# Level attention: summing the exponentials per level in pairs of steps, with the probability buffer, the sum evacuation and the output pieces rescheduled

A Trainium2 kernel in raw Bass, reviewed for correctness before it was run.

## The reference

~~~python
import numpy as np
import jax
import jax.numpy as jnp
def _softmax(x, axis=-1):
    return jax.nn.softmax(x, axis=axis)
def _gelu(x):
    return jax.nn.gelu(x, approximate=True)
def _silu(x):
    return jax.nn.silu(x)
def _sigmoid(x):
    return jax.nn.sigmoid(x)
def _layernorm(x, axis=-1, eps=1e-05):
    m = jnp.mean(x, axis=axis, keepdims=True)
    v = jnp.var(x, axis=axis, keepdims=True)
    return (x - m) / jnp.sqrt(v + eps)
def _scatter_add(tgt, idx, src, axis=0):
    return tgt.at[idx].add(src)
def _segment_sum(src, seg, n):
    return jax.ops.segment_sum(src, seg, n)
kernel_name = 'mk_lm_tower_d1_tok_ids1024_r4_4f51e9'
def setup_inputs(seed: int=0):
    np.random.seed(seed)
    _w = jnp.asarray
    def _rec_inputs():
        import jax
        import jax.numpy as jnp
        _rk = jax.random.key(seed)
        x = jax.random.randint(jax.random.fold_in(_rk, 1), (8, 256), 0, 200, jnp.int32)
        return x
    x = _rec_inputs()
    def _L0_tok_setup():
        import jax, jax.numpy as jnp
        import numpy as np
        NUM_LEVELS = 32
        SCALE = 0.15
        OPEN_TOKENS = jnp.array([40, 91, 123], dtype=jnp.int32)
        CLOSE_TOKENS = jnp.array([41, 93, 125], dtype=jnp.int32)
        def _compute_levels(token_ids, num_levels):
            is_open = (token_ids[..., None] == OPEN_TOKENS).any(-1)
            is_close = (token_ids[..., None] == CLOSE_TOKENS).any(-1)
            delta = is_open.astype(jnp.int32) - is_close.astype(jnp.int32)
            def step(lvl, d):
                lvl = jnp.clip(lvl + d, 0, num_levels - 1)
                return (lvl, lvl)
            init = jnp.zeros(token_ids.shape[0], dtype=jnp.int32)
            _, levels = jax.lax.scan(step, init, delta.T)
            return levels.T
        key = jax.random.key(seed)
        k1, k2 = jax.random.split(key)
        token_ids = jax.random.randint(k1, (8, 2048), 0, 200, dtype=jnp.int32)
        level_emb = jax.random.normal(k2, (NUM_LEVELS, 256), dtype=jnp.float32)
        return {'token_ids': token_ids, 'level_emb': level_emb}
    _L0_tok_all = _L0_tok_setup()
    _L0_tok_in = {k: v for k, v in _L0_tok_all.items() if k in ('level_emb',)}
    del _L0_tok_all
    def _L0_attn_setup():
        import jax, jax.numpy as jnp
        import numpy as np
        import math
        D_MODEL = 256
        NUM_HEADS = 16
        D_K = D_MODEL // NUM_HEADS
        MAX_LEN = 512
        B, S = (2, 256)
        key = jax.random.key(seed)
        ks = jax.random.split(key, 10)
        lin_scale = 1.0 / math.sqrt(D_MODEL)
        Wq = jax.random.uniform(ks[0], (D_MODEL, D_MODEL), jnp.float32, -lin_scale, lin_scale)
        Wk = jax.random.uniform(ks[1], (D_MODEL, D_MODEL), jnp.float32, -lin_scale, lin_scale)
        Wv = jax.random.uniform(ks[2], (D_MODEL, D_MODEL), jnp.float32, -lin_scale, lin_scale)
        Wo = jax.random.uniform(ks[3], (D_MODEL, D_MODEL), jnp.float32, -lin_scale, lin_scale)
        bq = jnp.zeros((D_MODEL,), jnp.float32)
        bk = jnp.zeros((D_MODEL,), jnp.float32)
        bv = jnp.zeros((D_MODEL,), jnp.float32)
        bo = jnp.zeros((D_MODEL,), jnp.float32)
        er_bound = math.sqrt(6.0 / (MAX_LEN + D_K))
        Er = jax.random.uniform(ks[4], (MAX_LEN, D_K), jnp.float32, -er_bound, er_bound)
        x = jax.random.normal(ks[5], (B, S, D_MODEL), jnp.float32)
        return {'x': x, 'Wq': Wq, 'bq': bq, 'Wk': Wk, 'bk': bk, 'Wv': Wv, 'bv': bv, 'Wo': Wo, 'bo': bo, 'Er': Er}
    _L0_attn_all = _L0_attn_setup()
    _L0_attn_in = {k: v for k, v in _L0_attn_all.items() if k in ('Wq', 'bq', 'Wk', 'bk', 'Wv', 'bv', 'Wo', 'bo', 'Er')}
    del _L0_attn_all
    def _L0_ffn_setup():
        import jax, jax.numpy as jnp
        import numpy as np
        D_MODEL = 256
        N_HEADS = 16
        D_HEAD = D_MODEL // N_HEADS
        N_EXPERTS = 8
        TOP_K = 2
        D_FF = 512
        EPS = 1e-06
        def rmsnorm(x, w):
            return x * jax.lax.rsqrt(jnp.mean(x * x, axis=-1, keepdims=True) + EPS) * w
        def swiglu(x, w_gate, w_up, w_down):
            return jax.nn.silu(x @ w_gate) * (x @ w_up) @ w_down
        key = jax.random.key(seed)
        ks = jax.random.split(key, 16)
        s = 0.02
        B, S = (2, 512)
        return {'X': jax.random.normal(ks[0], (B, S, D_MODEL), dtype=jnp.float32), 'norm1_w': jnp.ones((D_MODEL,), jnp.float32), 'norm2_w': jnp.ones((D_MODEL,), jnp.float32), 'wq': jax.random.normal(ks[1], (D_MODEL, D_MODEL), jnp.float32) * s, 'wk': jax.random.normal(ks[2], (D_MODEL, D_MODEL), jnp.float32) * s, 'wv': jax.random.normal(ks[3], (D_MODEL, D_MODEL), jnp.float32) * s, 'wo': jax.random.normal(ks[4], (D_MODEL, D_MODEL), jnp.float32) * s, 'router_w': jax.random.normal(ks[5], (D_MODEL, N_EXPERTS), jnp.float32) * s, 'sh_gate': jax.random.normal(ks[6], (D_MODEL, D_FF), jnp.float32) * s, 'sh_up': jax.random.normal(ks[7], (D_MODEL, D_FF), jnp.float32) * s, 'sh_down': jax.random.normal(ks[8], (D_FF, D_MODEL), jnp.float32) * s, 'e_gate': jax.random.normal(ks[9], (N_EXPERTS, D_MODEL, D_FF), jnp.float32) * s, 'e_up': jax.random.normal(ks[10], (N_EXPERTS, D_MODEL, D_FF), jnp.float32) * s, 'e_down': jax.random.normal(ks[11], (N_EXPERTS, D_FF, D_MODEL), jnp.float32) * s}
    _L0_ffn_all = _L0_ffn_setup()
    _L0_ffn_in = {k: v for k, v in _L0_ffn_all.items() if k in ('norm1_w', 'norm2_w', 'wq', 'wk', 'wv', 'wo', 'router_w', 'sh_gate', 'sh_up', 'sh_down', 'e_gate', 'e_up', 'e_down')}
    del _L0_ffn_all
    return {'x': x, 'L0_tok_level_emb': _L0_tok_in['level_emb'], 'L0_attn_Wq': _L0_attn_in['Wq'], 'L0_attn_bq': _L0_attn_in['bq'], 'L0_attn_Wk': _L0_attn_in['Wk'], 'L0_attn_bk': _L0_attn_in['bk'], 'L0_attn_Wv': _L0_attn_in['Wv'], 'L0_attn_bv': _L0_attn_in['bv'], 'L0_attn_Wo': _L0_attn_in['Wo'], 'L0_attn_bo': _L0_attn_in['bo'], 'L0_attn_Er': _L0_attn_in['Er'], 'L0_ffn_norm1_w': _L0_ffn_in['norm1_w'], 'L0_ffn_norm2_w': _L0_ffn_in['norm2_w'], 'L0_ffn_wq': _L0_ffn_in['wq'], 'L0_ffn_wk': _L0_ffn_in['wk'], 'L0_ffn_wv': _L0_ffn_in['wv'], 'L0_ffn_wo': _L0_ffn_in['wo'], 'L0_ffn_router_w': _L0_ffn_in['router_w'], 'L0_ffn_sh_gate': _L0_ffn_in['sh_gate'], 'L0_ffn_sh_up': _L0_ffn_in['sh_up'], 'L0_ffn_sh_down': _L0_ffn_in['sh_down'], 'L0_ffn_e_gate': _L0_ffn_in['e_gate'], 'L0_ffn_e_up': _L0_ffn_in['e_up'], 'L0_ffn_e_down': _L0_ffn_in['e_down']}
def reference(x, L0_tok_level_emb, L0_attn_Wq, L0_attn_bq, L0_attn_Wk, L0_attn_bk, L0_attn_Wv, L0_attn_bv, L0_attn_Wo, L0_attn_bo, L0_attn_Er, L0_ffn_norm1_w, L0_ffn_norm2_w, L0_ffn_wq, L0_ffn_wk, L0_ffn_wv, L0_ffn_wo, L0_ffn_router_w, L0_ffn_sh_gate, L0_ffn_sh_up, L0_ffn_sh_down, L0_ffn_e_gate, L0_ffn_e_up, L0_ffn_e_down):
    import jax
    import jax.numpy as jnp
    def _L0_tok_ref(token_ids, level_emb):
        import jax, jax.numpy as jnp
        import numpy as np
        NUM_LEVELS = 32
        SCALE = 0.15
        OPEN_TOKENS = jnp.array([40, 91, 123], dtype=jnp.int32)
        CLOSE_TOKENS = jnp.array([41, 93, 125], dtype=jnp.int32)
        def _compute_levels(token_ids, num_levels):
            is_open = (token_ids[..., None] == OPEN_TOKENS).any(-1)
            is_close = (token_ids[..., None] == CLOSE_TOKENS).any(-1)
            delta = is_open.astype(jnp.int32) - is_close.astype(jnp.int32)
            def step(lvl, d):
                lvl = jnp.clip(lvl + d, 0, num_levels - 1)
                return (lvl, lvl)
            init = jnp.zeros(token_ids.shape[0], dtype=jnp.int32)
            _, levels = jax.lax.scan(step, init, delta.T)
            return levels.T
        levels = _compute_levels(token_ids, NUM_LEVELS)
        hierarchy_pos = level_emb[levels]
        return hierarchy_pos * SCALE
    def _L0_attn_ref(x, Wq, bq, Wk, bk, Wv, bv, Wo, bo, Er):
        import jax, jax.numpy as jnp
        import numpy as np
        import math
        D_MODEL = 256
        NUM_HEADS = 16
        D_K = D_MODEL // NUM_HEADS
        MAX_LEN = 512
        B, S = (2, 256)
        Bsz, Slen, Dm = x.shape
        H, dk = (NUM_HEADS, D_K)
        def proj(W, b):
            y = jnp.einsum('bsd,ed->bse', x, W) + b
            return y.reshape(Bsz, Slen, H, dk).transpose(0, 2, 1, 3)
        Q = proj(Wq, bq)
        K = proj(Wk, bk)
        V = proj(Wv, bv)
        AC = jnp.einsum('bhid,bhjd->bhij', Q, K)
        rel_pos = jnp.arange(Slen - 1, -Slen, -1)
        idx = rel_pos + (Slen - 1)
        Er_emb = Er[idx]
        BD_full = jnp.einsum('bhid,md->bhim', Q, Er_emb)
        i_idx = jnp.arange(Slen)[:, None]
        m_idx = Slen - 1 - i_idx + jnp.arange(Slen)[None, :]
        BD = BD_full[:, :, i_idx, m_idx]
        scores = (AC + BD) / math.sqrt(dk)
        attn = jax.nn.softmax(scores, axis=-1)
        out = jnp.einsum('bhij,bhjd->bhid', attn, V)
        out = out.transpose(0, 2, 1, 3).reshape(Bsz, Slen, Dm)
        return jnp.einsum('bsd,ed->bse', out, Wo) + bo
    def _L0_ffn_ref(X, norm1_w, norm2_w, wq, wk, wv, wo, router_w, sh_gate, sh_up, sh_down, e_gate, e_up, e_down):
        import jax, jax.numpy as jnp
        import numpy as np
        D_MODEL = 256
        N_HEADS = 16
        D_HEAD = D_MODEL // N_HEADS
        N_EXPERTS = 8
        TOP_K = 2
        D_FF = 512
        EPS = 1e-06
        def rmsnorm(x, w):
            return x * jax.lax.rsqrt(jnp.mean(x * x, axis=-1, keepdims=True) + EPS) * w
        def swiglu(x, w_gate, w_up, w_down):
            return jax.nn.silu(x @ w_gate) * (x @ w_up) @ w_down
        B, S, d = X.shape
        scale = 1.0 / jnp.sqrt(jnp.asarray(D_HEAD, X.dtype))
        h = rmsnorm(X, norm1_w)
        q = (h @ wq).reshape(B, S, N_HEADS, D_HEAD)
        k = (h @ wk).reshape(B, S, N_HEADS, D_HEAD)
        v = (h @ wv).reshape(B, S, N_HEADS, D_HEAD)
        scores = jnp.einsum('bshd,bthd->bhst', q, k) * scale
        attn = jax.nn.softmax(scores, axis=-1)
        ctx = jnp.einsum('bhst,bthd->bshd', attn, v).reshape(B, S, d)
        X = X + ctx @ wo
        h2 = rmsnorm(X, norm2_w).reshape(B * S, d)
        logits = h2 @ router_w
        probs = jax.nn.softmax(logits, axis=-1)
        topw, topi = jax.lax.top_k(probs, TOP_K)
        topw = jax.nn.softmax(topw, axis=-1)
        combine = jnp.sum(jax.nn.one_hot(topi, N_EXPERTS, dtype=h2.dtype) * topw[..., None], axis=1)
        shared = swiglu(h2, sh_gate, sh_up, sh_down)
        gate = jnp.einsum('td,edf->etf', h2, e_gate)
        up = jnp.einsum('td,edf->etf', h2, e_up)
        eout = jnp.einsum('etf,efd->etd', jax.nn.silu(gate) * up, e_down)
        spec = jnp.einsum('etd,te->td', eout, combine)
        moe_out = (shared + spec).reshape(B, S, d)
        return X + moe_out
    h = _L0_tok_ref(x, L0_tok_level_emb)
    h = h + _L0_attn_ref(_layernorm(h, axis=-1), L0_attn_Wq, L0_attn_bq, L0_attn_Wk, L0_attn_bk, L0_attn_Wv, L0_attn_bv, L0_attn_Wo, L0_attn_bo, L0_attn_Er)
    h = h + _L0_ffn_ref(_layernorm(h, axis=-1), L0_ffn_norm1_w, L0_ffn_norm2_w, L0_ffn_wq, L0_ffn_wk, L0_ffn_wv, L0_ffn_wo, L0_ffn_router_w, L0_ffn_sh_gate, L0_ffn_sh_up, L0_ffn_sh_down, L0_ffn_e_gate, L0_ffn_e_up, L0_ffn_e_down)
    return h
_drawn_inputs = setup_inputs
def setup_inputs(seed=0):
    import zlib
    import numpy as np
    out = dict(_drawn_inputs(seed))
    spreads = {'L0_attn_bq': (0.0, 0.329),
     'L0_attn_bk': (0.0, 2.0),
     'L0_attn_bv': (0.0, 0.1),
     'L0_attn_bo': (0.0, 0.1),
     'L0_ffn_norm1_w': (1.0, 0.6),
     'L0_ffn_norm2_w': (1.0, 0.6)}
    factors = {'L0_attn_Er': 8.0,
     'L0_ffn_wq': 8.0,
     'L0_ffn_wk': 8.0,
     'L0_ffn_router_w': 4.582,
     'L0_ffn_e_gate': 3.769,
     'L0_ffn_e_up': 3.645,
     'L0_ffn_e_down': 3.78,
     'L0_ffn_sh_gate': 2.856,
     'L0_ffn_sh_down': 2.745}
    for name, (base, spread) in spreads.items():
        noise = np.random.default_rng([zlib.crc32(name.encode()), seed]).standard_normal(out[name].shape)
        drawn = base * np.exp(spread * noise) if base else spread * noise
        out[name] = jnp.asarray(drawn.astype(out[name].dtype))
    for name, factor in factors.items():
        out[name] = (out[name] * factor).astype(out[name].dtype)
    return out
~~~

## The kernel before

This version passed the check below.

Parts that the change does not touch are left out, as marked.

~~~python
import concourse.bass as bass
from concourse import mybir
from contextlib import ExitStack
F32 = mybir.dt.float32
F32R = mybir.dt.float32r
BF16 = mybir.dt.bfloat16
I32 = mybir.dt.int32
U32 = mybir.dt.uint32
ALU = mybir.AluOpType
ACT = mybir.ActivationFunctionType
AX = mybir.AxisListType
B, S, D = 8, 256, 256
T = B * S
H, DK = 16, 16
L = 32
E, F = 8, 512
P = 128
NT = T // P
DC = D // P
FC = F // P
QK_SCALE = 1.0 / DK ** 0.5
EMB_SCALE = 0.15
LN_EPS, RMS_EPS = 1e-5, 1e-6
LEFT = (0, 0, 1, 0, 2, 1)
RIGHT = (0, 1, 0, 2, 0, 1)
SLOTS = len(LEFT)
KP = SLOTS * DK
L3 = 3 * L
HG = 4
NG = H // HG
BP = 4
NQUAD = B // BP
QI = 8
CH = 32
STEPS = CH // QI
COLS = NG * BP * QI * HG
PADV = 32
SLOTS_X = (2 * T + E * (P - 1)) // P
PAY = 4
DX = D + PAY
class Shared:
    pass
def names(n):
    return [str(i) for i in range(n)]
def first(i):
    return isinstance(i, int) and i == 0
class Chain:
    def __init__(self, eng, sem):
# ... lines 49 to 61 left out
def build_program(nc, a, outs):
    ctx = ExitStack()
    with ctx:
        def sem(name):
            return ctx.enter_context(nc.semaphore(name))
        def kept(name, shape, dt):
            return ctx.enter_context(nc.sbuf_tensor(name, shape, dt))
        g = Shared()
        g.sem = sem
        g.ps = ctx.enter_context(nc.psum_tensor("ps", [P, 8, 512], F32))
# ... lines 72 to 74 left out
        g.xs = nc.dram_tensor("expert_in", [SLOTS_X * P, DX], F32, kind="Internal").ap()
        g.qd = nc.dram_tensor("qk_parts", [2, 3, D, T], BF16, kind="Internal").ap()
# ... lines 77 to 87 left out
        with ExitStack() as mid:
            g.QK = mid.enter_context(nc.sbuf_tensor("QK", [KP, 2, 2, H, S], BF16))
            g.OT = mid.enter_context(nc.sbuf_tensor("OT", [P, NT, NG, P], F32))
            with ExitStack() as low:
                def lo(name, shape, dt):
                    return low.enter_context(nc.sbuf_tensor(name, shape, dt))
# ... lines 94 to 114 left out
def tables(nc, g, a):
# ... lines 116 to 121 left out
    with ExitStack() as c:
        def sb(n, sh, dt):
            return c.enter_context(nc.sbuf_tensor("t_" + n, sh, dt))
# ... lines 125 to 130 left out
        emb, xt, bo = sb("emb", [L, D], F32), sb("xt", [L, D], F32), sb("bo", [L, D], F32)
        st, mv, half = sb("st", [L, 6], F32), sb("mv", [L, 4], F32), sb("half", [L, 1], F32)
        xT = sb("xT", [P, DC, L], F32)
        W = sb("W", [P, 3, DC, D], F32)
# ... lines 135 to 139 left out
        KT = sb("KT", [P, NG, KP], BF16)
# ... lines 141 to 143 left out
        EP = sb("EP", [P, 4, SLOTS, DK], BF16)
# ... lines 145 to 149 left out
        TILES = 2 * B
        CUT = 6
        OWN = (range(0, CUT), range(CUT, TILES))
        levT = ps[:, 4].bitcast(BF16)[:, 512:512 + 2 * B]
        with nc.Block() as block:
# ... lines 155 to 169 left out
            def _(act):
# ... lines 171 to 181 left out
                def one_hot(x):
                    act.wait_ge(s_ohb[1], x + 1)
                    nc.scalar.activation(sq[:, x % 2], ps[:, 2 + x % 2], ACT.Square, bias=code[:, 1:2]).then_inc(s_sq, 1)
                    act.wait_ge(s_sq, x + 1)
                    nc.scalar.activation(ohx[:, OWN[1][x]], sq[:, x % 2], ACT.Relu, bias=one[:], scale=-1.0).then_inc(s_ohx[1], 1)
                for x in range(4):
                    one_hot(x)
# ... lines 189 to 199 left out
            def _(pool):
                G = nc.gpsimd
# ... lines 202 to 224 left out
            def _(dve):
                do = Chain(dve, s_dve)
                V = nc.vector
                do(V.memset(zer[:], 0.0))
                dve.wait_ge(s_in[1], 16)
                do(V.tensor_scalar(emb[:], emb[:], EMB_SCALE, None, ALU.mult))
                do(V.bn_stats(st[:], emb[:]))
                do(V.bn_aggr(mv[:, 0:2], st[:]))
                V.tensor_scalar(mv[:, 2:3], mv[:, 1:2], LN_EPS, None, ALU.add).then_inc(s_ln, 1)
                dve.wait_ge(s_in[4], 16)
# ... lines 235 to 285 left out
            def _(pe):
# ... lines 287 to 294 left out
                for n in range(2):
# ... lines 296 to 299 left out
                    last.then_inc(s_proj, 1)
                for k in range(BP):
                    for c_ in range(DC):
                        last = mm(ps[k * L:(k + 1) * L, 7, 0:D], xT[:, c_], W[:, 2, c_], start=c_ == 0, stop=c_ == DC - 1, skip_group_check=True)
# ... lines 304 to 307 left out
                    for b in (2 * q, 2 * q + 1):
                        last = mm(ps[0:L3, q % 2, (b % 2) * S:(b % 2 + 1) * S], selB[:, b, 0:L3], lev[:], start=True, stop=True)
                    last.then_inc(s_lvp, 1)
                def codes(k, x):
                    if x >= 2:
                        pe.wait_ge(s_ohx[k], x - 1)
                    elif k == 0:
                        pe.wait_ge(s_oh, 3 + x)
                    c0 = OWN[k][x] * 512
                    mm(ps[:, 2 * k + x % 2], selB[:, c0 // (S * HG)], lev4[:].rearrange("b s h -> b (s h)")[:, c0 % (S * HG):c0 % (S * HG) + 512],
                       start=True, stop=True).then_inc(s_ohb[k], 1)
                pe.wait_ge(s_selb, 1)
                pe.wait_ge(s_lv, 2)
                for x in range(2):
                    codes(1, x)
                for q in range(2):
                    levels(q)
                for x in range(2, 4):
                    codes(1, x)
                pe.wait_ge(s_idb, 2)
                pe.wait_ge(s_er, 1)
                for n in range(4):
                    last = nc.tensor.transpose(ps[0:KP, 4].bitcast(BF16)[:, n * P:(n + 1) * P], EP[:, n].rearrange("p s d -> p (s d)"), g.identB[:])
                last.then_inc(s_erT, 1)
                codes(1, 4)
                pe.wait_ge(s_sp, 1)
                for n, t in enumerate((g.QT, KT)):
                    for k in range(NG):
                        last = nc.tensor.transpose(ps[0:KP, 5 + n].bitcast(BF16)[:, k * P:(k + 1) * P], t[:, k], g.identB[:])
                last.then_inc(s_qkT, 1)
                codes(1, 5)
                for q in range(2, 4):
                    levels(q)
                for x in range(2):
                    codes(0, x)
                pe.wait_ge(s_qkTc, 2)
                for h in range(H):
                    last = mm(ps[(h % HG) * L:(h % HG + 1) * L, 7, (h // HG) * L:(h // HG + 1) * L], qkT[:, 0, h], qkT[:, 1, h], start=True, stop=True,
                              skip_group_check=True)
                last.then_inc(s_ac, 1)
                pe.wait_ge(s_act, 1)
                for j in range(2):
                    last = nc.tensor.transpose(levT[:, j * B:(j + 1) * B], lev[:, j * P:(j + 1) * P], g.identB[0:B, 0:B])
                last.then_inc(s_lvt, 1)
                for x in range(2, CUT):
                    codes(1, x + 4)
                    codes(0, x)
def level_attention(nc, g):
    sem, ps = g.sem, g.ps
    (s_evac, s_mx, s_tr, s_m, s_qp, s_qb, s_ap, s_ab, s_w, s_ws, s_pv, s_ot) = (
        sem("la_" + n) for n in "evac halfmax turned max q_made q_kept a_made a_kept sums sums_kept out out_kept".split())
    s_built, s_ready, s_exp = ([sem("la_" + n + k) for k in names(2)] for n in ("built", "ready", "exp"))
    s_end = [sem("la_end" + k) for k in names(2)]
    NS = S // QI
    N = NQUAD * NS
    CHUNKS = N // STEPS
    HALF = P // QI
    PER = P // CH
    PIECES = 2 * BP
    UNITS = CHUNKS * NG
    FIRST = STEPS + 1
    BANKS = ((6, 7), (2, 3))
    with ExitStack() as c:
        def sb(n, sh, dt):
            return c.enter_context(nc.sbuf_tensor("la_" + n, sh, dt))
        def flat(x, pattern):
            return x[:].rearrange(pattern)
        QB = flat(g.V2, "p t h d -> p (t h d)")[:, 0:2 * NG * BP * CH * HG // 2].bitcast(BF16)[0:KP].rearrange(
            "p (f g b i h) -> p f g b i h", f=2, g=NG, b=BP, i=CH)
        AQ = flat(g.XS, "p t d -> p (t d)")[:, 0:2 * NG * BP * CH * HG // 2].bitcast(BF16)[0:L3].rearrange(
            "p (f g b i h) -> p f g b i h", f=2, g=NG, b=BP, i=CH)
        WS = flat(g.HS, "p t d -> p (t d)").rearrange("p (r g h i) -> p r g h i", r=2, g=NG, h=HG)
        held = flat(g.SU, "p c f -> p (c f)").bitcast(BF16).rearrange("p (k n c) -> p k n c", k=2, n=2)
        SA, SM = held[:, 0], held[:, 1]
        m = sb("m", [P, 2, 4], BF16)
        PT = sb("PT", [P, 2, 2, COLS], F32)
        XT = ps[:, 4].bitcast(BF16)[:, 0:512]
        OUT = ps[:, BANKS[0][0], 0:2 * P]
        with nc.Block() as block:
            def last_step(u):
                return max(u - FIRST, -1)
            def piece_of(n):
                r, x = divmod(n - HALF - 1, HALF)
                if n > HALF and x % 2 == 0 and x // 2 < PIECES:
                    return r, x // 2
            LATE = NQUAD * 2 - 1
            @block.tensor
            def _(pe):
                mm = nc.tensor.matmul
                def make_unit(u):
                    ch, grp = divmod(u, NG)
                    quad, i0 = divmod(ch * CH, S)
                    first_ = u < FIRST
                    banks = BANKS[u % 2] if first_ else BANKS[0]
                    rhs = g.OHX[:, quad * BP:(quad + 1) * BP, i0:i0 + CH, :]
                    need = u - 1 if first_ else u
                    if need > 0:
                        pe.wait_ge(s_qb, need)
                    if piece_of(u - FIRST):
                        r, x = piece_of(u - FIRST)
                        pe.wait_ge(s_ot, r * PIECES + x + 1)
                    mm(ps[0:KP, banks[0]], g.QT[:, grp], rhs, start=True, stop=True).then_inc(s_qp, 1)
                    if need > 0:
                        pe.wait_ge(s_ab, need)
                    mm(ps[0:L3, banks[1]], g.ACP[:, grp], rhs, start=True, stop=True).then_inc(s_ap, 1)
                def build(n, jh):
                    quad, step = divmod(n, NS)
                    ch, k = divmod(n, STEPS)
                    if k == 0 and jh == 0:
                        pe.wait_ge(s_qb, max((ch + 1) * NG, min(FIRST, UNITS)))
                        pe.wait_ge(s_ab, max((ch + 1) * NG, min(FIRST, UNITS)))
                    if n >= 2:
                        pe.wait_ge(s_exp[jh], n - 1)
                    bank = ps[:, 2 * (n % 2) + jh].rearrange("p (g b i h) -> p g b i h", g=NG, b=BP, i=QI)
                    at = slice(k * QI, (k + 1) * QI)
                    for b in range(BP):
                        w0 = (quad * BP + b) * S + jh * P
                        mm(bank[:, :, b], g.OH3[:, w0:w0 + P], AQ[:, ch % 2, :, b, at], start=b == 0, stop=False, skip_group_check=True)
                    for i in range(QI):
                        w0 = S - (step * QI + i) + jh * P
                        last = mm(bank[:, :, :, i], g.ErT[:, w0:w0 + P], QB[:, ch % 2, :, :, k * QI + i], start=False, stop=False,
                                  skip_group_check=True)
                    last.then_inc(s_built[jh], 1)
                def turn(n):
                    pe.wait_ge(s_mx, n + 1)
                    for q in range(4):
                        last = nc.tensor.transpose(XT[:, q * P:(q + 1) * P], SM[:, n % 2, q * P:(q + 1) * P], g.identB[:])
                    last.then_inc(s_tr, 1)
                def subtract_max(n):
                    pe.wait_ge(s_m, n + 1)
                    for jh in range(2):
                        for q in range(4):
                            last = mm(ps[:, 2 * (n % 2) + jh, q * P:(q + 1) * P], m[:, n % 2, q:q + 1].to_broadcast([P, P]), g.negIB[:],
                                      start=False, stop=True, skip_group_check=True)
                        last.then_inc(s_ready[jh], 1)
                def sum_levels(n, jh):
                    quad, st = n // NS, n % STEPS
                    pe.wait_ge(s_exp[jh], n + 1)
                    if jh == 0 and st == 0 and n:
                        pe.wait_ge(s_ws, n // STEPS)
                    p_ = PT[:, n % 2, jh].rearrange("p (g b x) -> p g b x", g=NG, b=BP)
                    for b in range(BP):
                        out = ps[b * L:(b + 1) * L, 5].rearrange("p (g t x) -> p g t x", g=NG, t=STEPS)[:, :, st]
                        last = mm(out, g.OHT[:, jh, quad * BP + b], p_[:, :, b], start=jh == 0, stop=jh == 1, skip_group_check=True)
                    if jh and st == STEPS - 1:
                        last.then_inc(s_w, 1)
                def weigh(r, x, kept):
                    b, gp = divmod(x, 2)
                    if x == 0:
                        pe.wait_ge(s_ws, (r + 1) * PER)
                    pe.wait_ge(s_qb, kept)
                    for k in range(2):
                        for h in range(HG):
                            grp = 2 * gp + k
                            last = mm(OUT[h * PADV:(h + 1) * PADV, k * P:(k + 1) * P], g.VT[b * L:(b + 1) * L, grp * HG + h],
                                      WS[b * L:(b + 1) * L, r % 2, grp, h], start=True, stop=True, skip_group_check=True)
                    last.then_inc(s_pv, 1)
                def weigh_late(b):
                    if b == 0:
                        pe.wait_ge(s_ws, (LATE + 1) * PER)
                        pe.wait_ge(s_exp[0], N)
                        pe.wait_ge(s_exp[1], N)
                    for grp in range(NG):
                        for h in range(HG):
                            last = mm(ps[h * PADV:(h + 1) * PADV, b, grp * P:(grp + 1) * P], g.VT[b * L:(b + 1) * L, grp * HG + h],
                                      WS[b * L:(b + 1) * L, LATE % 2, grp, h], start=True, stop=True, skip_group_check=True)
                    last.then_inc(s_end[b % 2], 1)
                for u in range(FIRST):
                    make_unit(u)
                for jh in range(2):
                    build(0, jh)
                for n in range(N):
                    if n + 1 < N:
                        build(n + 1, 0)
                    turn(n)
                    if n + 1 < N:
                        build(n + 1, 1)
                    if n:
                        sum_levels(n - 1, 0)
                    if piece_of(n):
                        weigh(*piece_of(n), min(n + FIRST, UNITS))
                    subtract_max(n)
                    if n + FIRST < UNITS:
                        make_unit(n + FIRST)
                    if n:
                        sum_levels(n - 1, 1)
                for jh in range(2):
                    sum_levels(N - 1, jh)
                for b in range(BP):
                    weigh_late(b)
            @block.scalar
            def _(act):
                def keep_unit(u):
                    ch, grp = divmod(u, NG)
                    bank = BANKS[u % 2][1] if u < FIRST else BANKS[0][1]
                    act.wait_ge(s_ap, u + 1)
                    nc.scalar.activation(AQ[:, ch % 2, grp].rearrange("p b i h -> p (b i h)"), ps[0:L3, bank], ACT.Copy).then_inc(s_ab, 1)
                def copy_half(n):
                    act.wait_ge(s_built[0], n + 1)
                    nc.scalar.activation(SA[:, n % 2], ps[:, 2 * (n % 2)], ACT.Copy).then_inc(s_evac, 1)
                def keep_out(r, x):
                    b, gp = divmod(x, 2)
                    t = ((r // 2) * BP + b) * 2 + r % 2
                    act.wait_ge(s_pv, r * PIECES + x + 1)
                    nc.scalar.activation(g.OT[:, t, 2 * gp:2 * gp + 2], OUT.rearrange("p (g i) -> p g i", g=2), ACT.Copy).then_inc(s_ot, 1)
                for u in range(FIRST):
                    keep_unit(u)
                copy_half(0)
                for n in range(N):
                    if n + 1 < N:
                        copy_half(n + 1)
                    if piece_of(n):
                        keep_out(*piece_of(n))
                    for jh in range(2):
                        act.wait_ge(s_ready[jh], n + 1)
                        nc.scalar.activation(PT[:, n % 2, jh], ps[:, 2 * (n % 2) + jh], ACT.Exp, scale=QK_SCALE).then_inc(s_exp[jh], 1)
                    if n + FIRST < UNITS:
                        keep_unit(n + FIRST)
                for b in (1, 3):
                    act.wait_ge(s_end[1], b // 2 + 1)
                    t = ((LATE // 2) * BP + b) * 2 + LATE % 2
                    nc.scalar.activation(g.OT[:, t], ps[:, b].rearrange("p (g i) -> p g i", g=NG), ACT.Copy).then_inc(s_ot, 1)
            @block.vector
            def _(dve):
                def keep_unit(u):
                    ch, grp = divmod(u, NG)
                    bank = BANKS[u % 2][0] if u < FIRST else BANKS[0][0]
                    dve.wait_ge(s_qp, u + 1)
                    nc.vector.tensor_copy(QB[:, ch % 2, grp].rearrange("p b i h -> p (b i h)"), ps[0:KP, bank]).then_inc(s_qb, 1)
                def halves_max(n):
                    dve.wait_ge(s_built[1], n + 1)
                    dve.wait_ge(s_evac, n + 1)
                    nc.vector.tensor_tensor(SM[:, n % 2], ps[:, 2 * (n % 2) + 1], SA[:, n % 2], ALU.max).then_inc(s_mx, 1)
                def keep_sums(ch):
                    r, part = divmod(ch, PER)
                    dve.wait_ge(s_w, ch + 1)
                    nc.vector.tensor_copy(WS[:, r % 2, :, :, part * CH:(part + 1) * CH],
                                          ps[:, 5].rearrange("p (g i h) -> p g h i", g=NG, h=HG)).then_inc(s_ws, 1)
                for u in range(FIRST):
                    keep_unit(u)
                halves_max(0)
                for n in range(N):
                    dve.wait_ge(s_tr, n + 1)
                    nc.vector.reduce_max(m[:, n % 2], XT.rearrange("p (q j) -> p q j", q=4), AX.X).then_inc(s_m, 1)
                    if n + 1 < N:
                        halves_max(n + 1)
                    if n + FIRST < UNITS:
                        keep_unit(n + FIRST)
                    if n and n % STEPS == 0:
                        keep_sums(n // STEPS - 1)
                keep_sums(CHUNKS - 1)
                for b in (0, 2):
                    dve.wait_ge(s_end[0], b // 2 + 1)
                    t = ((LATE // 2) * BP + b) * 2 + LATE % 2
                    nc.vector.tensor_copy(g.OT[:, t], ps[:, b].rearrange("p (g i) -> p g i", g=NG)).then_inc(s_ot, 1)
GT = 2
GN = NT // GT
GC = GT * P
def pe_turn_rows(nc, pe, g, s, i):
    pe.wait_ge(s.ots, i + 1)
    if not first(i):
        pe.wait_ge(s.at, i)
    for k in range(GT):
        for grp in range(NG):
            last = nc.tensor.transpose(g.ps[:, k, grp * P:(grp + 1) * P], s.OTs[:, k, grp], g.identF[:])
    last.then_inc(s.rows, 1)
def pe_turn_att(nc, pe, g, s, i):
    pe.wait_ge(s.at, i + 1)
    if not first(i):
        pe.wait_ge(s.attc, i)
    for k in range(GT):
        for c in range(DC):
            last = nc.tensor.transpose(g.ps[:, 2, c * GC + k * P:c * GC + (k + 1) * P], s.AT[:, k, c * P:(c + 1) * P], g.identF[:])
    last.then_inc(s.att, 1)
def act_keep_att(nc, act, g, s, i, s_h):
    act.wait_ge(s.att, i + 1)
    if not first(i):
        act.wait_ge(s_h, i)
    nc.scalar.activation(s.ATT[:], g.ps[:, 2].rearrange("p (c t) -> p c t", c=DC), ACT.Copy).then_inc(s.attc, 1)
def dve_fetch_sums(nc, dve, g, s, i):
    nc.vector.tensor_copy(s.OTs[:], g.OT[:, bass.ds(i * GT, GT)]).then_inc(s.ots, 1)
def dve_divide_heads(nc, dve, g, s, i):
    dve.wait_ge(s.rows, i + 1)
    if not first(i):
        dve.wait_ge(s.at, i)
    rows = g.ps[:, 0:GT].rearrange("p k (h d) -> p (k h) d", d=PADV)
    nc.vector.reciprocal(s.rec[:], rows[:, :, DK]).then_inc(s.recip, 1)
    dve.wait_ge(s.recip, i + 1)
    if not first(i):
        dve.wait_ge(s.att, i)
    nc.vector.tensor_tensor(s.AT[:].rearrange("p k (h d) -> p (k h) d", d=DK), rows[:, :, 0:DK],
                            s.rec[:].unsqueeze(2).to_broadcast([P, GT * H, DK]), ALU.mult).then_inc(s.at, 1)
def head_buffers(g, c, nc, tag):
    def sb(n, sh):
        return c.enter_context(nc.sbuf_tensor(tag + n, sh, F32))
    s = Shared()
    s.OTs, s.AT, s.ATT, s.rec = sb("OTs", [P, GT, NG, P]), sb("AT", [P, GT, D]), sb("ATT", [P, DC, GC]), sb("rec", [P, GT * H])
    s.ots, s.rows, s.recip, s.at, s.att, s.attc = (g.sem(tag + n) for n in ("ots", "rows", "recip", "at", "att", "attc"))
    return s
def project(nc, g, a):
    sem, ps = g.sem, g.ps
    (s_h, s_hs, s_var, s_rs, s_x, s_ms, s_r2, s_hn, s_ht, s_htc, s_moved, s_v, s_vk, s_dv, s_half, s_apart) = (
        sem("pj_" + n) for n in "h hs var rs x ms r2 hn ht htc moved v vkept dve half apart".split())
    s_q, s_hi, s_r1, s_mi, s_lo = ([sem("pj_" + n + k) for k in "qk"] for n in ("made_", "high_", "rest_", "mid_", "low_"))
    s_st = [sem("pj_stored" + n) for n in names(2)]
    with ExitStack() as c:
        def sb(n, sh, dt):
            return c.enter_context(nc.sbuf_tensor("pj_" + n, sh, dt))
        s = head_buffers(g, c, nc, "pj_")
        st, mv, half = sb("st", [P, GT, 6], F32), sb("mv", [P, GT, 8], F32), sb("half", [P, GT], F32)
        hn, hT = sb("hn", [P, GT, D], F32), sb("hT", [P, DC, GC], F32)
        w1 = sb("w1", [P, D], F32)
        W = sb("W", [P, 3, DC, D], F32)
# ... lines 621 to 623 left out
        with nc.Block() as block:
            @block.sync
            def _(sp):
# ... lines 627 to 634 left out
                for t in range(GN):
                    store(t)
                    if t >= 2:
                        b, part = divmod(t - 2, 3)
                        sp.wait_ge(s_st[b], 32)
                        load_packed(g, sp, b, b, range(2 * part, 2 * part + 2))
# ... lines 641 to 717 left out
            def _(act):
                def copy(out, in_):
                    return nc.scalar.activation(out, in_, ACT.Copy)
                def residual(i):
                    act.wait_ge(s_h, i + 1)
# ... lines 723 to 762 left out
            def _(dve):
                V = nc.vector
# ... lines 765 to 770 left out
                def moments(i):
                    dve.wait_ge(s_hs, i + 1)
                    for k in range(GT):
                        do(V.bn_stats(st[:, k], g.HS[:, bass.ds(i * GT + k, 1)].rearrange("p o d -> p (o d)")), s_apart)
                        do(V.bn_aggr(mv[:, k, 0:2], st[:, k]))
                    V.tensor_scalar(mv[:, :, 2], mv[:, :, 1], LN_EPS, None, ALU.add).then_inc(s_var, 1)
                def layer_norm(i):
# ... lines 778 to 824 left out
def full_attention(nc, g):
    sem, ps = g.sem, g.ps
    (s_sc, s_max, s_lg, s_exp, s_pv, s_ot, s_vs, s_pad) = (sem("fa_" + n) for n in "scores max less exp pv out values pad".split())
    s_ld, QK = g.s_ld, g.QK
    HP = H // 2
    with ExitStack() as c:
        def sb(n, sh, dt):
            return c.enter_context(nc.sbuf_tensor("fa_" + n, sh, dt))
        m = sb("m", [P, 2, H, 2], BF16)
        PT = sb("PT", [P, 2, 4, 2, S], F32)
        Vs = sb("Vs", [P, 2, 2, H, PADV], F32)
        with nc.Block() as block:
# ... lines 837 to 843 left out
            def _(pe):
# ... lines 845 to 852 left out
                def less_max(b, par, hp):
                    if hp >= 2:
                        pe.wait_ge(s_exp, b * HP + hp - 1)
                    pe.wait_ge(s_max, b * H + 2 * hp + 2)
                    for k in range(2):
                        h = 2 * hp + k
                        bank = ps[:, 2 + 2 * (hp % 2) + k]
                        for jh in range(2):
                            mm(bank[:, jh * S:(jh + 1) * S], QK[:, par, 1, h, jh * P:(jh + 1) * P], QK[:, par, 0, h],
                               start=jh == 0, stop=False, skip_group_check=True)
                        for jh in range(2):
                            for half in range(2):
                                at = jh * S + half * P
                                last = mm(bank[:, at:at + P], m[:, par, h, half:half + 1].to_broadcast([P, P]), g.negIB[:],
                                          start=False, stop=True, skip_group_check=True)
                    last.then_inc(s_lg, 1)
                def weigh(b, par, grp):
                    pe.wait_ge(s_exp, b * HP + 2 * grp + 2)
                    if grp % 2 == 0:
                        pe.wait_ge(s_ot, b * 2 + grp // 2 + 1)
                    for jh in range(2):
                        for k in range(4):
                            last = mm(ps[32 * k:32 * k + PADV, 6 + grp // 2, (grp % 2) * S:(grp % 2 + 1) * S],
                                      Vs[:, par, jh, 4 * grp + k], PT[:, grp % 2, k, jh], start=jh == 0, stop=jh == 1, skip_group_check=True)
                    last.then_inc(s_pv, 1)
                def begin(b, par, loaded):
# ... lines 879 to 881 left out
                LOADED = 2 * SLOTS * 16
                def sequence(t, par, more):
# ... lines 884 to 887 left out
                    for hp in range(HP):
                        less_max(b, par, hp)
                        for h in (2 * hp + 4, 2 * hp + 5):
                            if h < H:
                                scores(b, par, h)
                        if hp % 2 == 0 and hp:
                            weigh(b, par, hp // 2 - 1)
                    if more:
# ... lines 896 to 910 left out
            def _(act):
                with act.Fori(0, B // 2) as t:
                    for par in range(2):
                        b = 2 * t + par
                        nc.scalar.activation(Vs[:, par, :, :, 0:DK], g.V2[:, bass.ds(2 * b, 2)], ACT.Copy).then_inc(s_vs, 1)
                        for hp in range(HP):
# ... lines 917 to 919 left out
                            grp, k = hp // 2, 2 * (hp % 2)
                            nc.scalar.activation(PT[:, grp % 2, k:k + 2], ps[:, 2 + 2 * (hp % 2):4 + 2 * (hp % 2)].rearrange("p k (j i) -> p k j i", j=2),
                                                 ACT.Exp, scale=QK_SCALE).then_inc(s_exp, 1)
            @block.vector
            def _(dve):
# ... lines 925 to 931 left out
                def sequence(t, par, before):
                    b = 2 * t + par
                    for h in range(H):
                        dve.wait_ge(s_sc, b * H + h + 1)
                        nc.vector.reduce_max(m[:, par, h], ps[:, h % 2].rearrange("p (f j) -> p f j", f=2), AX.X).then_inc(s_max, 1)
                        if h == 1 and before:
                            keep_out(b - 1, 1)
                        if h == 13:
# ... lines 940 to 946 left out
def route(nc, g, a):
# ... lines 948 to 950 left out
    with ExitStack() as c:
        def sb(n, sh, dt):
            return c.enter_context(nc.sbuf_tensor("rt_" + n, sh, dt))
        s = head_buffers(g, c, nc, "rt_")
        st, mv, half = sb("st", [P, GT, 6], F32), sb("mv", [P, GT, 6], F32), sb("half", [P, GT], F32)
        X2, hn, hT = sb("X2", [P, GT, D], F32), sb("hn", [P, GT, D], F32), sb("hT", [P, DC, GC], F32)
        w2, W, rw = sb("w2", [P, D], F32), sb("W", [P, DC, D], F32), sb("rw", [P, DC, E], F32)
        with nc.Block() as block:
# ... lines 959 to 1033 left out
            def _(dve):
                V = nc.vector
                do = Chain(dve, s_dv)
                def moments(i):
# ... lines 1038 to 1042 left out
                    for k in range(GT):
                        do(V.bn_stats(st[:, k], X2[:, k]), s_apart)
                        do(V.bn_aggr(mv[:, k, 0:2], st[:, k]))
                    do(V.tensor_tensor(mv[:, :, 2], mv[:, :, 0], mv[:, :, 0], ALU.mult))
                    do(V.tensor_tensor(mv[:, :, 2], mv[:, :, 2], mv[:, :, 1], ALU.add))
# ... lines 1048 to 1083 left out
def experts(nc, g, a, outs):
# ... lines 1085 to 1093 left out
    NS = SLOTS_X
    with ExitStack() as c:
        def sb(n, sh, dt):
            return c.enter_context(nc.sbuf_tensor("ex_" + n, sh, dt))
        WG, WU, WD = sb("WG", [P, E, DC, F], F32), sb("WU", [P, E, DC, F], F32), sb("WD", [P, E, FC, D], F32)
        SG, SU, SD = g.SG, g.SU, g.SD
        sil, hidS = sb("sil", [P, 2, 512], F32), sb("hidS", [P, FC, 512], F32)
        v8, ix, es = sb("v8", [P, NT, E], F32), sb("ix", [P, NT, E], U32), sb("es", [P, NT, E], F32)
        fx, p, ed, iota = sb("fx", [P, NT, 2], F32), sb("p", [P, NT, 4], F32), sb("ed", [P, NT], F32), sb("iota", [P, E], F32)
        before, ones, place, tile_no = sb("before", [P, P], F32), sb("ones", [P, P], BF16), sb("place", [P, E, NT], F32), sb("tile_no", [P, NS, E], F32)
        befB, mem = sb("befB", [P, P], BF16), sb("mem", [P, E, NT], BF16)
        tot, run, cnt, base = sb("tot", [P, E, NT], F32), sb("run", [P, E, NT], F32), sb("cnt", [P, E], F32), sb("base", [P, E], F32)
        zer, tl, incl, cmp_ = sb("zer", [P, E * NT], F32), sb("tl", [P, E], F32), sb("incl", [P, E], F32), sb("cmp", [P, E, NT], F32)
        pos, pp, pf, pidx = sb("pos", [P, E, NT], F32), sb("pp", [P, NT, E], F32), sb("pf", [P, 2, NT], F32), sb("pidx", [P, 2, NT], U32)
        ce, ef, eo, eid = sb("ce", [P, NS, E], F32), sb("ef", [P, NS], F32), sb("eo", [1, NS], F32), sb("eid", [1, NS], I32)
        ids = sb("ids", [P, NT], F32)
        XR, xT = sb("XR", [P, 2, DX], F32), sb("xT", [P, 2, DC, P], F32)
# ... lines 1111 to 1113 left out
        with nc.Block() as block:
            @block.sync
            def _(sp):
# ... lines 1117 to 1131 left out
                load_slot(2, 0)
                with sp.Fori(0, NS // 2 - 1) as t:
                    load_slot(2 * t + 3, 1)
                    load_slot(2 * t + 4, 0)
            @block.gpsimd
            def _(pool):
# ... lines 1138 to 1150 left out
                add_slot(0, 0, 0)
                with pool.Fori(0, NS // 2) as t:
                    add_slot(2 * t + 1, 1, t * 16 + 16)
                    add_slot(2 * t + 2, 0, t * 16 + 16)
                for n in range(2):
                    pool.wait_ge(s_add[n], (NS + 1 - n) // 2 * 16)
            @block.tensor
            def _(pe):
# ... lines 1159 to 1217 left out
                def expert_of(s):
                    return pe.value_load(eid[0:1, bass.ds(s, 1)], min_val=0, max_val=(E - 1) * DC * F)
                e = expert_of(0)
                turn_x(0, (0, 16, False))
                gate_up(0, 0, e)
                with pe.Fori(0, NS // 2) as t:
                    es = [expert_of(2 * t + i) for i in range(3)]
                    turn_x(2 * t + 1, (1, t * 16 + 16, True))
# ... lines 1226 to 1231 left out
                    down_slot(2 * t + 1, 1, es[1])
                turn_hidden(NS - 1, 0)
                down_slot(NS - 1, 0, expert_of(NS - 1))
            @block.scalar
            def _(act):
                A = nc.scalar.activation
                for n in range(4 * FC):
                    if n == FC:
                        act.wait_ge(s_d, 1)
                        A(es[:], es[:], ACT.Exp).then_inc(s_e, 1)
                        act.wait_ge(s_dd, 1)
                        A(ed[:], ed[:], ACT.Exp).then_inc(s_ee, 1)
                    act.wait_ge(s_hid, n + 1)
                    if n >= 2:
# ... lines 1246 to 1252 left out
                rows_gate(0, 0)
                with act.Fori(0, NS // 2) as t:
                    rows_gate(2 * t + 1, 1)
                    rows_gate(2 * t + 2, 0)
            @block.vector
            def _(dve):
                V = nc.vector
# ... lines 1260 to 1294 left out
                def places():
# ... lines 1296 to 1312 left out
                    V.tensor_copy(pidx[:], pf[:]).then_inc(s_pos, 1)
                    do(V.tensor_tensor(ce[:], tile_no[:], incl[:].unsqueeze(1).to_broadcast([P, NS, E]), ALU.is_ge))
                    do(V.reduce_sum(ef[:], ce[:], AX.X))
                    do(V.tensor_scalar(ef[:], ef[:], float(E - 1), None, ALU.min))
# ... lines 1317 to 1365 left out
                trip(0, True)
                with dve.Fori(1, NS // 2 - 1) as t:
                    do.enter(t - 1, 6)
                    trip(t, True)
                do.leave(NS // 2 - 2)
                trip(NS // 2 - 1, False)
                keep_turned(NS - 1, 0)
                keep_y(NS - 1, 0, NS // 2 * 16)
def kernel(**inputs):
    import numpy as np
    import concourse.bacc as bacc
    from concourse.bass_utils import run_bass_kernel_spmd
    def given(name):
        return np.asarray(inputs[name])
    def rows(w):
        return np.ascontiguousarray(w.reshape(DC, P, -1).transpose(1, 0, 2))
    def stacked(w):
        return np.swapaxes(w.reshape(w.shape[:-1] + (NG, HG, DK)), -3, -2).reshape(w.shape[:-1] + (HG, NG * DK))
    sel = np.zeros((B, B, P), np.float32)
    sel[np.arange(B), np.arange(B)] = 1
# ... lines 1386 to 1409 left out
    aps = {n: nc.dram_tensor("in_" + n, v.shape, mybir.dt.from_np(v.dtype), kind="ExternalInput").ap() for n, v in arrays.items()}
    out = nc.dram_tensor("out", [T + P, D], F32, kind="ExternalOutput").ap()
    build_program(nc, aps, out)
    r = run_bass_kernel_spmd(nc, [{"in_" + n: v for n, v in arrays.items()}], core_ids=[0])
    return r.results[0]["out"][:T].reshape(B, S, D)
~~~

## The change

The level-attention loop used to run its per-level sum matmuls once per step of eight queries. The change runs them once per pair of steps, so each matmul streams 256 columns instead of 128 and the OHT weights are loaded half as often. PT gains a pair axis so that two steps of exponentials can be held while the previous pair is summed. The evacuation of the sums and the weighing pieces move one step later, and the last piece of each half is placed one step after its predecessor so that everything still fits in the 64 steps.

~~~diff
--- before.py
+++ after.py
@@ -363,8 +363,10 @@
     CHUNKS = N // STEPS
     HALF = P // QI
     PER = P // CH
     PIECES = 2 * BP
+    AT = [2 * x for x in range(PIECES - 1)] + [2 * PIECES - 3]
+    PAIRS = STEPS // 2
     UNITS = CHUNKS * NG
     FIRST = STEPS + 1
     BANKS = ((6, 7), (2, 3))
     with ExitStack() as c:
@@ -379,18 +381,18 @@
         WS = flat(g.HS, "p t d -> p (t d)").rearrange("p (r g h i) -> p r g h i", r=2, g=NG, h=HG)
         held = flat(g.SU, "p c f -> p (c f)").bitcast(BF16).rearrange("p (k n c) -> p k n c", k=2, n=2)
         SA, SM = held[:, 0], held[:, 1]
         m = sb("m", [P, 2, 4], BF16)
-        PT = sb("PT", [P, 2, 2, COLS], F32)
+        PT = sb("PT", [P, 2, 2, 2, COLS], F32)
         XT = ps[:, 4].bitcast(BF16)[:, 0:512]
         OUT = ps[:, BANKS[0][0], 0:2 * P]
         with nc.Block() as block:
             def last_step(u):
                 return max(u - FIRST, -1)
             def piece_of(n):
-                r, x = divmod(n - HALF - 1, HALF)
-                if n > HALF and x % 2 == 0 and x // 2 < PIECES:
-                    return r, x // 2
+                r, x = divmod(n - HALF - 2, HALF)
+                if n > HALF + 1 and x in AT:
+                    return r, AT.index(x)
             LATE = NQUAD * 2 - 1
             @block.tensor
             def _(pe):
                 mm = nc.tensor.matmul
@@ -439,18 +441,18 @@
                         for q in range(4):
                             last = mm(ps[:, 2 * (n % 2) + jh, q * P:(q + 1) * P], m[:, n % 2, q:q + 1].to_broadcast([P, P]), g.negIB[:],
                                       start=False, stop=True, skip_group_check=True)
                         last.then_inc(s_ready[jh], 1)
-                def sum_levels(n, jh):
-                    quad, st = n // NS, n % STEPS
-                    pe.wait_ge(s_exp[jh], n + 1)
-                    if jh == 0 and st == 0 and n:
-                        pe.wait_ge(s_ws, n // STEPS)
-                    p_ = PT[:, n % 2, jh].rearrange("p (g b x) -> p g b x", g=NG, b=BP)
+                def sum_levels(y, jh):
+                    quad, st = 2 * y // NS, y % PAIRS
+                    pe.wait_ge(s_exp[jh], 2 * y + 2)
+                    if jh == 0 and st == 0 and y:
+                        pe.wait_ge(s_ws, y // PAIRS)
+                    p_ = PT[:, y % 2, jh].rearrange("p t (g b x) -> p g b t x", g=NG, b=BP)
                     for b in range(BP):
-                        out = ps[b * L:(b + 1) * L, 5].rearrange("p (g t x) -> p g t x", g=NG, t=STEPS)[:, :, st]
+                        out = ps[b * L:(b + 1) * L, 5].rearrange("p (g t x) -> p g t x", g=NG, t=STEPS)[:, :, 2 * st:2 * st + 2]
                         last = mm(out, g.OHT[:, jh, quad * BP + b], p_[:, :, b], start=jh == 0, stop=jh == 1, skip_group_check=True)
-                    if jh and st == STEPS - 1:
+                    if jh and st == PAIRS - 1:
                         last.then_inc(s_w, 1)
                 def weigh(r, x, kept):
                     b, gp = divmod(x, 2)
                     if x == 0:
@@ -481,19 +483,19 @@
                         build(n + 1, 0)
                     turn(n)
                     if n + 1 < N:
                         build(n + 1, 1)
-                    if n:
-                        sum_levels(n - 1, 0)
+                    if n % 2 and n >= 3:
+                        sum_levels((n - 3) // 2, 1)
                     if piece_of(n):
                         weigh(*piece_of(n), min(n + FIRST, UNITS))
                     subtract_max(n)
                     if n + FIRST < UNITS:
                         make_unit(n + FIRST)
-                    if n:
-                        sum_levels(n - 1, 1)
+                    if n % 2 == 0 and n >= 2:
+                        sum_levels(n // 2 - 1, 0)
                 for jh in range(2):
-                    sum_levels(N - 1, jh)
+                    sum_levels(N // 2 - 1, jh)
                 for b in range(BP):
                     weigh_late(b)
             @block.scalar
             def _(act):
@@ -519,9 +521,9 @@
                     if piece_of(n):
                         keep_out(*piece_of(n))
                     for jh in range(2):
                         act.wait_ge(s_ready[jh], n + 1)
-                        nc.scalar.activation(PT[:, n % 2, jh], ps[:, 2 * (n % 2) + jh], ACT.Exp, scale=QK_SCALE).then_inc(s_exp[jh], 1)
+                        nc.scalar.activation(PT[:, n // 2 % 2, jh, n % 2], ps[:, 2 * (n % 2) + jh], ACT.Exp, scale=QK_SCALE).then_inc(s_exp[jh], 1)
                     if n + FIRST < UNITS:
                         keep_unit(n + FIRST)
                 for b in (1, 3):
                     act.wait_ge(s_end[1], b // 2 + 1)
@@ -552,9 +554,9 @@
                     if n + 1 < N:
                         halves_max(n + 1)
                     if n + FIRST < UNITS:
                         keep_unit(n + FIRST)
-                    if n and n % STEPS == 0:
+                    if n > STEPS and n % STEPS == 1:
                         keep_sums(n // STEPS - 1)
                 keep_sums(CHUNKS - 1)
                 for b in (0, 2):
                     dve.wait_ge(s_end[0], b // 2 + 1)
~~~

## The check

The check is the build for the chip, then a run in the instruction-level simulator with its race detector on. The run must end, and the outputs must be finite and agree with the reference within bounds. The ways it can end:

A. it passes
B. a data race: two accesses to the same memory (SBUF, PSUM or DRAM) that nothing orders, a PSUM bank conflict among them
C. a semaphore race: a wait that different increments can meet, or an increment or clear that is not ordered with a wait and can change what the wait sees
D. deadlock or hang: instructions wait on each other for ever, whether the build finds the cycle, the simulator stops, or the run times out
E. NaN or inf turns up in an output or on the way
F. wrong values: finite, but they differ from the reference by more than the check allows
G. a read of memory that was never written or still holds another tile's data, or an access out of bounds
H. the build refuses the kernel: no space, an operand or instruction that the hardware rules do not allow, or a check of the builder such as low-precision accumulation
I. the chip stops the program with an error

## The review, before the run

Constants: N = 64, STEPS = 4, PAIRS = 2, HALF = 16, FIRST = 5, UNITS = 64, PIECES = 8, and AT = [0, 2, 4, 6, 8, 10, 12, 13]. Pieces fall at n = 18..30 even and 31, then 34..46 and 47, then 50..62 and 63.

**PT.** Exp(n) writes `PT[:, n // 2 % 2, jh, n % 2]`. Pair y is read at iteration 2y+2 (jh 0) and 2y+3 (jh 1). The slot is next written by Exp(2y+4), which waits for `s_ready` from subtract_max(2y+4), later on PE than both reads. The reads wait for `s_exp[jh] >= 2y + 2`, so both halves are written. Safe.

**Bank 5.** The order is (y,0), (y,1), (y+1,0), with no second group open in between. `s_w` rises once per odd y, 16 times in all. Chunk c ends at iteration 4c+5, and DVE keeps it at n = 4c+5. PE waits for `s_ws >= c+1` at iteration 4c+6. Counts agree and there is no cycle. Pairs 0..30 are summed in the loop and 31 after it.

**Shapes.** `p_[:, :, b]` is [128, 4, 2, 32] and the output slice is [32, 4, 2, 32], so t and x keep their old places.

**WS.** Piece 0 of half r runs at n = 18+16r and needs keep_sums(4r+3), done at DVE step 17+16r. WS[0] is overwritten from n = 37, after the last read at 31. WS[1] is overwritten from n = 53, after the last read at 47. Safe.

**Space.** PT grows from 8 to 16 KiB per partition. The visible buffers leave room, though the allocations are not all shown.

**OUT (bank 6, columns 0:256).** This place deserves the least trust. Every piece writes the same region, and `weigh` itself waits only for `s_qb` (plus `s_ws` when x is 0). It never waits for `s_ot`. While units are still being made, `make_unit` at the same n waits for `s_ot`, which covers the adjacent pieces 30/31 and 46/47. Units end at u = 63, made at n = 58, so pieces at 60, 62 and 63 lack that wait.

- 60 to 62: build(62) waits for `s_exp >= 61`. Exp(60) follows keep_out of step 60 on ACT, so this is ordered.
- 62 to 63: at iteration 62, build(63) and sum_levels(30, 0) ask only for `s_exp >= 62`, which is Exp(61). At iteration 63 there is no build, and sum_levels(30, 1) again asks for 62.
- turn(63) waits for `s_mx >= 64`, which reaches ACT through `s_evac >= 64`. That is copy_half(63), which ACT issues before `keep_out(*piece_of(n))` of step 62.
- `s_m >= 63` and `s_qb >= 64` give nothing about that ACT read either.

So weigh(2, 7) on PE may write OUT while ACT's keep_out(2, 6) is still to read it or is reading it. keep_out increments `s_ot` to 23, and no one waits for 23. The old schedule spaced tail pieces two steps apart, and its sum_levels(n-1, 0) waited for `s_exp[0] >= n` just before `weigh`. Both protections have gone at this one point. The Trainium skill's PSUM page also makes overlapping TensorE writes and ScalarE reads in one bank and quadrant a collision.

In simulated time PE has subtract_max(62), two sum calls and turn(63) in between, so values may well come out right. A detector that works from ordering should still report the pair.

Other counts are safe: `s_pv` reaches 24, `weigh_late` waits for all Exps before using banks 0 to 3, and XT, SA, SM and m keep their old ordering chains.

Chances: A 9%, B 83%, C 1%, D 2%, E 1%, F 1%, G 1%, H 2%, I 0%.

Forecast: B.

## The result

The version failed with a data race.

~~~text
PsumBankConflict: PSUM bank conflict (core 0): PE WRITE(ps) and the earlier Activation READ(ps) both use PSUM bank 6, partitions 0-31, and nothing orders them: the earlier instruction is Activation instruction #306 and engine PE is only synchronized with Activation instructions through #305. Two engines may not access one 2048-byte PSUM bank within the same 32-partition quadrant at the same time, reads included and whether or not their bytes overlap (here partitions 0-127 on Activation and 0-31 on PE): the bank is one single-ported RAM per partition and the hardware does not arbitrate. On trn2 the NEFF runs to completion and NRT reports TRAINIUM_NC_ERROR_TYPE_PSUM_COLLISION (NRT_EXEC_COMPLETED_WITH_ERR, code 1004), a colliding read can return corrupted data and a colliding Activation or DVE write is mostly dropped; measured for every pairing of a PE write, an Activation read or write and a DVE read or write in one block, clean across quadrants and across banks. Order the two with a semaphore wait, or put them on different banks. (neuron-cc's scheduler fences such pairs, in a pass concourse does not run; Tile serializes the accesses to each PSUM bank.)
Prior Instruction I-4471 : ACT Activation wait:S[la_out]>=23 out=[dt.float32@OT_set+7168:[[8192, 128], [1, 256]]] in=[dt.float32@ps_set+3072:[[4096, 128], [1, 256]], 0, 1, 0] func=ActivationFunctionType.Copy  update:S[la_out_kept]++1
Current Instruction I-3826 :  PE Matmult wait:S[la_q_kept]>=64 out=[dt.float32@ps_set+3072:[[4096, 32], [1, 128]]] in=[dt.float32@HS_set+394240:[[4096, 32], [1, 128]], dt.float32@VT_set+49408:[[512, 32], [1, 32]]] start_tensor_calc=True stop_tensor_calc=True tile_size=(32, 32) tile_position=(96, 0) 
~~~

## The repair

A later version passed the same check. Against the failing version:

~~~diff
--- before.py
+++ after.py
@@ -452,18 +452,20 @@
                         out = ps[b * L:(b + 1) * L, 5].rearrange("p (g t x) -> p g t x", g=NG, t=STEPS)[:, :, 2 * st:2 * st + 2]
                         last = mm(out, g.OHT[:, jh, quad * BP + b], p_[:, :, b], start=jh == 0, stop=jh == 1, skip_group_check=True)
                     if jh and st == PAIRS - 1:
                         last.then_inc(s_w, 1)
                 def weigh(r, x, kept):
                     b, gp = divmod(x, 2)
                     if x == 0:
                         pe.wait_ge(s_ws, (r + 1) * PER)
                     pe.wait_ge(s_qb, kept)
+                    if r or x:
+                        pe.wait_ge(s_ot, r * PIECES + x)
                     for k in range(2):
                         for h in range(HG):
                             grp = 2 * gp + k
                             last = mm(OUT[h * PADV:(h + 1) * PADV, k * P:(k + 1) * P], g.VT[b * L:(b + 1) * L, grp * HG + h],
                                       WS[b * L:(b + 1) * L, r % 2, grp, h], start=True, stop=True, skip_group_check=True)
                     last.then_inc(s_pv, 1)
                 def weigh_late(b):
                     if b == 0:
                         pe.wait_ge(s_ws, (LATE + 1) * PER)
~~~

## Why

The two instructions in the message can be identified by counting. The Activation read waits for `la_out` >= 23, and `keep_out` waits for `r * PIECES + x + 1`, so it is r = 2, x = 6. Its destination offset 7168 agrees: b = 3, gp = 0, t = 14, and 14 × 512 = 7168.

The PE write sits at row position 96, so b = 3. Its `HS_set` offset 394240 is 96 × 4096 + 1024, which is group 2, head 0. That makes gp = 1 and x = 7, so it is the first matmul of `weigh(2, 7)`. It writes partitions 0-31, columns 0:128 of bank 6, which the Activation read also covers. The bytes overlap, as well as the bank.

With `AT` = [0, 2, 4, 6, 8, 10, 12, 13] and pieces starting at n = 18 + 16r, piece (2, 6) falls at n = 62 and piece (2, 7) at n = 63. Every piece writes the same `OUT`. `weigh` waits for `s_qb`, and for `s_ws` when x is 0. It does not wait for `s_ot`, which is the count that says OUT has been read.

Up to then other waits did that work by accident:

- `make_unit` waits for `s_ot` at a piece's own trip, but the last unit is made at n = 58.
- `build(n + 1, jh)` at trip n waits for `s_exp[jh]` >= n. Exp(n - 1) follows the keep_out of trip n - 1 on ACT, so this covers neighbouring pieces too. It runs only while n + 1 < N, so trip 63 has none.
- The old `sum_levels(n - 1, 0)`, just before `weigh`, waited for `s_exp[0]` >= n. At trip 63 that is Exp(62), which follows keep_out(2, 6).

In the new trip 63, `sum_levels(30, 1)` waits for only 2 × 30 + 2 = 62, which is Exp(61). `turn(63)` waits for `s_mx` >= 64, which reaches ACT through `s_evac` >= 64, that is `copy_half(63)`. ACT issues `copy_half(63)` at trip 62 immediately before `keep_out(2, 6)`. This matches the tool: PE is synchronized through #305 and the read is #306.

Two edits were needed together. Shifting the pieces by one step left no room for a two-step gap, since the next even place would be trip 64, so the last two pieces became neighbours. Pairing the sums weakened the exp wait. A two-step gap would have been covered by build(63), and the old sum wait would have covered a one-step gap.

The repair adds two lines to `weigh`: `if r or x:` and `pe.wait_ge(s_ot, r * PIECES + x)`. For (2, 7) this waits for 23, the value keep_out(2, 6) produces when its read is complete. That is a real order between reader and writer, so it cures the race. It cannot deadlock, because keep_out(2, 6) and the ACT instructions ahead of it in this block wait on PE work (`weigh(2, 6)`, `build(63, 0)` and earlier) that PE issues before `weigh(2, 7)`. For the other pieces it repeats orders that already hold. The repair diff contains nothing else, and the later version passed.

The evidence does not settle whether the two instructions overlapped in simulated time, nor whether the values would have come out right. PE has `subtract_max(62)`, two sum calls and `turn(63)` between the two pieces, so the gap may usually be long enough.

## On a chip

It could do harm: nothing in the code holds the PE write back from the Activation read, and the Trainium skill's PSUM page says that such an overlap in one bank and quadrant raises a collision error and mostly returns wrong data to the reader. A late enough read could also pick up the next piece's sums, since the same bytes are rewritten. Whether the timing on a chip would bring the two together is not shown.

## The review in hindsight

The forecast was right, and it named the exact pair: weigh(2, 7) on PE against keep_out(2, 6) on ACT, in bank 6. The deciding step was to follow each wait at trips 62 and 63 to the ACT instruction it proves complete, and to find that `s_evac` >= 64 stops at copy_half(63), one instruction short of keep_out. The tool's #305 and #306 confirm that step.

One point could have been fuller. The review credits `make_unit` with covering 30/31 and 46/47. `build` at trips 31 and 47 covers them as well, through `s_exp`. The sharper statement is that n = 63 is the only trip with a piece, a neighbour one step before it, and no build.

## What to carry to other kernels

When a change moves or thins out waits, list every buffer that those waits were protecting by accident, and not only the buffer they name. For a PSUM region reused each trip, have the writer wait on the reader's own completion count; a wait on an instruction that the reader's engine issues just before the read proves nothing about the read. Check the last trips separately, because guards such as `n + 1 < N` and `n + FIRST < UNITS` remove the waits that kept the earlier trips safe.
